# A change to a kernel

A Trainium2 kernel in raw Bass. Each change is traced through the code before it is run; then its result is given, and at the end why.

## The inputs

From the reference program:

~~~python
kernel_name = 'mk_seq_postln_d2_jaxref_r4_8d3733'
~~~

The reference program's inputs, by name, type and shape:

~~~text
L0_attn_x: float32 [16, 512, 256]
L0_attn_w_qkv: float32 [768, 256]
L0_attn_b_qkv: float32 [768]
L0_attn_w_out: float32 [256, 256]
L0_attn_b_out: float32 [256]
L0_ffn_gate_w: float32 [16, 256]
L0_ffn_w1: float32 [16, 256, 256]
L0_ffn_w2: float32 [16, 256, 256]
L0_ffn_shared_gu: float32 [512, 256]
L0_ffn_shared_down: float32 [256, 256]
L1_attn_Wq: float32 [256, 256]
L1_attn_bq: float32 [256]
L1_attn_Wk: float32 [256, 16]
L1_attn_bk: float32 [16]
L1_attn_Wv: float32 [256, 16]
L1_attn_bv: float32 [16]
L1_attn_Wo: float32 [256, 256]
L1_attn_bo: float32 [256]
L1_ffn_gate_w: float32 [8, 256]
L1_ffn_w_gate: float32 [8, 128, 256]
L1_ffn_w_up: float32 [8, 128, 256]
L1_ffn_w_down: float32 [8, 256, 128]
~~~

## The kernel

This version passes the check below. Parts that the changes do not touch are left out, as marked.

~~~python
from contextlib import ExitStack
import numpy as np
import concourse.bass as bass
from concourse import mybir
F32, F32R, BF16 = mybir.dt.float32, mybir.dt.float32r, mybir.dt.bfloat16
I32 = mybir.dt.int32
ALU, ACT, AX = mybir.AluOpType, mybir.ActivationFunctionType, mybir.AxisListType
P = 128
NB, S, D = 16, 512, 256
H, HD = 16, 16
TB = S // P
KC = D // P
HALF = HD // 2
GROUPS, GH = 4, 4
SPLITS = 3
STACK = SPLITS * HD
MAX_ROW = P - 2
LEAD = 7
# ... lines 19 to 22 left out
def at(eng, sem, value):
    if not isinstance(value, int) or value > 0:
        eng.wait_ge(sem, value)
def at_most(value, most):
    return min(value, most) if isinstance(value, int) else value
def at_alone(eng, sem, value, passed):
    at(eng, sem, value)
    if not isinstance(value, int):
        eng.sem_inc(passed, 1)
class Chain:
    def __init__(self, eng, sem, per_two):
        self.eng, self.sem, self.n, self.per_two = eng, sem, 0, per_two
    def then(self, instruction, alone=None):
        self.n = self.n + 1
        instruction.then_inc(self.sem, 1)
        if alone:
            at_alone(self.eng, self.sem, self.n, alone)
        else:
            self.eng.wait_ge(self.sem, self.n)
def over_batches(eng, body, first, looped, last, chain=None):
    lo, hi = looped
    for b in range(first, lo):
        body(b)
    before = chain.n if chain else 0
    with eng.Fori(0, (hi - lo) // 2) as i:
        if chain:
            chain.n = i * chain.per_two + before
        body(i * 2 + lo, 0)
        body(i * 2 + (lo + 1), 1)
    if chain:
        chain.n = before + (hi - lo) // 2 * chain.per_two
    for b in range(hi, last + 1):
        body(b)
def exists(b):
    return not isinstance(b, int) or 0 <= b < NB
def spread(ap, dims):
    return bass.AP(ap.tensor, ap.offset, [list(ap.ap[0])] + dims)
def product(pe, out, a, b, start=True, stop=True):
    pe.matmul(out, a[0], b[0], start=start, stop=False)
    pe.matmul(out, a[1], b[0], start=False, stop=False)
    return pe.matmul(out, a[0], b[1], start=False, stop=stop)
class WeightLoads:
    SLOTS = 4
    def __init__(self, nc, ctx):
        self.nc, self.n = nc, 0
        self.landed = [ctx.enter_context(nc.semaphore(f"weights_landed_{i}")) for i in range(self.SLOTS)]
        self.hi_done = ctx.enter_context(nc.semaphore("weights_hi"))
        self.lo_done = ctx.enter_context(nc.semaphore("weights_lo"))
    def load(self, specs, stage, constants, const_landed):
        landed, hi_done, lo_done, SLOTS, first = self.landed, self.hi_done, self.lo_done, self.SLOTS, self.n
        self.n = first + len(specs)
        jobs = list(enumerate(specs, first))
        def staged(n, like):
            dims = list(like.shape[1:])
            flat = stage[n % SLOTS][:, 0:int(np.prod(dims))]
            return flat if len(dims) == 1 else flat.rearrange("p (a b) -> p a b", a=dims[0])
        with self.nc.Block() as block:
            @block.sync
            def _(sp):
                for n, (src, hi, lo) in jobs:
                    if n - first >= SLOTS:
                        sp.wait_ge(lo_done, n - SLOTS + 1)
                    sp.dma_start(staged(n, src), src).then_inc(landed[n % SLOTS], DMA)
                for dst, src in constants:
                    sp.dma_start(dst, src).then_inc(const_landed, DMA)
                sp.wait_ge(const_landed, DMA * len(constants))
            @block.scalar
            def _(act):
                for n, (src, hi, lo) in jobs:
                    act.wait_ge(landed[n % SLOTS], DMA * (n // SLOTS + 1))
                    act.activation(hi, staged(n, src), ACT.Copy).then_inc(hi_done, 1)
            @block.vector
            def _(dve):
                for n, (src, hi, lo) in jobs:
                    dve.wait_ge(hi_done, n + 1)
                    dve.tensor_tensor(lo, staged(n, src), hi, ALU.subtract).then_inc(lo_done, 1)
def attention_layer(nc, sems, weights, passed, name, causal, x_in, x_out, w_qkv, b_qkv, w_out, b_out, tables, ident_in):
    NQ = 4 if causal else 3
    NV = 2 if causal else 1
    NE = 3 if causal else 4
    PW = 1280 if causal else TB * S
    KVH = H if causal else 1
    parts = [(0, 0, 0, 0), (1, 0, 128, 1), (1, 384, 384, 3), (2, 0, 256, 2)] if causal else [
        (kb, 0, 0, kb) for kb in range(TB)]
# ... lines 107 to 113 stand in the diff
    V_AT, XT_AT = ((4, 5), (7, 8)) if causal else ((4,), (8, 9))
    QK_AT, OT_AT, Y_AT, MAX_AT = 10, (7, 8), (11, 12), 1
    TURNS = ([("max", 0), ("max", 1), ("exp", 0), ("max", 2), ("max", 3), ("exp", 1), ("exp", 2), "sums", ("exp", 3)]
             if causal else
# ... lines 118 to 125 stand in the diff
        def sem(n):
            return nc.alloc_semaphore(name=f"{name}_{n}")
        q_dram = nc.dram_tensor(f"{name}_q_stacked", [NB, 2, HD, H, S], F32, kind="Internal").ap()
        k_dram = nc.dram_tensor(f"{name}_k_stacked", [NB, 2, HD, H, S], F32, kind="Internal").ap() if causal else None
        qs = sb("q_stack", [P, H, S], F32R)
        ks = sb("k_stack", [P, H if causal else 2, S], F32R)
        probs = sb("probs", [P, 2, GH, PW])
        vo = sb("v_ones", [P, 2, TB, KVH, 32])
        xn = sb("x_to_turn", [P, TB, D])
        xr = sb("x_residual", [P, TB, D])
        xt = [sb(f"xT_{p}", [P, KC, S], F32R) for p in ("hi", "lo")]
        qf = sb("q_projected", [P, 2, S])
        kf = sb("k_projected", [P, 2, S]) if causal else sb("k_projected", [HD, S])
        q_parts = sb("q_parts", [P, 2, 2, S], F32R)
        k_parts = sb("k_parts", [P, 2, 2, S], F32R) if causal else sb("k_parts", [HD, 2, S], F32R)
        mx = sb("row_max", [P, H * TB])
        mh = sb("max_parts", [GH * TB, 2, P], F32R)
        osb = sb("o_raw", [P, S])
        on = sb("o_normed", [P, TB, D])
        ot = [sb(f"oT_{p}", [P, KC, S], F32R) for p in ("hi", "lo")]
        den = sb("denominators", [P, 2, GH * TB])
        hb = sb("h", [P, 2, 2, D])
        stats = sb("stats", [P, 4, 6])
        mv = sb("mean_var", [P, 4, 2])
        veps = sb("var_eps", [P, 4])
        rstd = sb("rstd", [P, 4])
        mhalf = sb("minus_half", [P, 2])
        yo = sb("y_out", [P, TB, D])
        bo = sb("b_out", [P, D])
        ident = sb("identity", [P, P])
        QKC = 2 * D if causal else D + HD
        wqk = [sb(f"w_qk_{p}", [P, KC, QKC], F32R) for p in ("hi", "lo")]
        wv = [sb(f"w_v_{p}", [P, KC, VC], F32R) for p in ("hi", "lo")]
        wo = [sb(f"w_o_{p}", [P, KC, D], F32R) for p in ("hi", "lo")]
        bqk = sb("b_qk", [P, NQ])
        bv = sb("b_v", [P, VC])
        if causal:
            prods = sb("rope_products", [P, 4, S])
            rot = sb("rope_sums", [P, 2, S])
            cs = sb("cos_sin", [P, 2, S])
            mask = sb("causal_mask", [P, S], BF16)
            junk = sb("junk", [P, NM * S], BF16)
        def psum(n, banks):
            return ctx.enter_context(nc.psum_tensor(f"{name}_{n}", [P, banks, S], F32))
        m_ps = psum("ps_max", M_BANKS)
        e_ps = psum("ps_exp", E_BANKS)
        o_ps = psum("ps_o", 1)
        x0_ps = psum("ps_x0", 1)
        x1_ps = psum("ps_x1", 1)
        const_landed, const_made, ks_filled = sem("const_landed"), sem("const_made"), sem("ks_filled")
        CONSTS = 3 if causal else 2
        xn_landed, xr_landed, xr_biased = sem("xn_landed"), sem("xr_landed"), sem("xr_biased")
        q_written, k_written, max_landed = sem("q_written"), sem("k_written"), sem("max_landed")
        stack_landed = [sem(f"stack_landed_{g}") for g in range(GROUPS)]
        ks_landed, stored = sem("ks_landed"), sem("stored")
        m_scored, m_reduced, e_scored, e_exped, masked = (
            sem("m_scored"), sem("m_reduced"), sem("e_scored"), sem("e_exped"), sem("masked"))
        pv_done, o_evac, o_turned, o_normed = sem("pv_done"), sem("o_evac"), sem("o_turned"), sem("o_normed")
        mx_turned, mx_split = sem("mx_turned"), sem("mx_split")
        xt_turned, xt_hi, xt_split = sem("xt_turned"), sem("xt_hi"), sem("xt_split")
        qk_made, qk_evac, v_made, v_evac = sem("qk_made"), sem("qk_evac"), sem("v_made"), sem("v_evac")
        roped, summed = sem("roped"), sem("summed")
        q_hi, q_split, k_hi, k_split = sem("q_hi"), sem("q_split"), sem("k_hi"), sem("k_split")
        on_turned, on_hi, on_split = sem("on_turned"), sem("on_hi"), sem("on_split")
        y_made, y_evac, var_made, rstd_made, y_normed = (
            sem("y_made"), sem("y_evac"), sem("var_made"), sem("rstd_made"), sem("y_normed"))
        dve_order = sem("dve_order")
        dve_passed, pool_passed = passed
        stage = [probs.rearrange("p a b c -> p (a b c)")[:, i * 1024:(i + 1) * 1024] for i in range(WeightLoads.SLOTS)]
        weights.load([
            (w_qkv[0], *[w.rearrange("p c n -> p (c n)") for w in wqk]),
            (w_qkv[1], *[w.rearrange("p c n -> p (c n)") for w in wv]),
            (w_out, *[w.rearrange("p c n -> p (c n)") for w in wo]),
        ], stage, [(ident[:], ident_in), (bqk[:], b_qkv[0]), (bv[:], b_qkv[1]), (bo[:], b_out),
                   *([(cs[:], tables[0])] if causal else [])], const_landed)
        def x_start(b):
            x0 = (qk_evac, at_most((b + 2) * NQ, NB * NQ))
            if isinstance(b, int) and b <= 0:
                return x0, (mx_split, b + 1)
            return x0, (o_normed, (b - 1) * GROUPS + 2)
        with nc.Block() as block:
            @block.tensor
            def _(pe):
                def body(b, par=None):
                    par = b % 2 if isinstance(b, int) else par
                    free = dict(zip(("x0", "x1"), x_start(b)))
                    def bank(which, emptied):
                        at(pe, *free[which])
                        free[which] = emptied
                        return (x1_ps if which == "x1" else x0_ps)[:, 0, :]
                    for s in range(H):
                        g, j = divmod(s, GH)
                        bm, hm = (b, s + LEAD) if s + LEAD < H else (b + 1, s + LEAD - H)
                        def row_scores(*blocks):
                            if not exists(bm):
                                return
                            if hm % GH == 0 and blocks[0] == 0:
                                pe.wait_ge(stack_landed[hm // GH], (bm + 1) * (6 if causal else 3) * DMA)
                                if not causal and hm == 0:
                                    pe.wait_ge(ks_landed, (bm + 1) * 3 * DMA)
                            for qb in blocks:
# ... lines 227 to 236 stand in the diff
                        def exp_scores(i):
                            if not exists(b):
                                return
                            if i == 0 and j == 0:
                                pe.wait_ge(max_landed, (b * GROUPS + g + 1) * 2 * DMA)
                            bk, col, q0, kb = parts[i]
# ... lines 243 to 249 stand in the diff
                            if bk not in done[i + 1:]:
                                mm.then_inc(e_scored, 1)
                        def sums():
                            bp, gp = (b, g - 1) if g else (b - 1, GROUPS - 1)
                            if not exists(bp):
                                return
                            G = bp * GROUPS + gp
                            pp = par if bp is b else 1 - par
                            if j == 0:
                                if causal:
                                    pe.wait_ge(masked, (bp * H) + gp * GH + GH)
                                else:
                                    pe.wait_ge(e_exped, (bp * H + gp * GH + GH) * NE)
                                pe.wait_ge(v_evac, (bp + 1) * NV)
                                at(pe, o_evac, G)
                            kb = j
                            q0 = kb * P if causal else 0
                            c0 = start_of[kb]
                            for hh in range(GH):
                                head = gp * GH + hh if causal else 0
                                mm = pe.matmul(o_ps[32 * hh:32 * hh + 32, 0, q0:S], vo[:, pp, kb, head, :],
                                               probs[:, gp % 2, hh, c0:c0 + S - q0], start=kb == 0, stop=kb == TB - 1)
                            if j == GH - 1:
                                mm.then_inc(pv_done, 1)
                        for step in TURNS:
                            if step == "sums":
                                sums()
                            elif step[0] == "max":
                                row_scores(step[1])
                            else:
                                exp_scores(step[1])
                        if s in V_AT[:NV] and exists(b + 1):
                            i = V_AT.index(s)
                            pe.wait_ge(xt_split, (b + 2) * KC)
                            ps = bank("x0", (v_evac, (b + 1) * NV + i + 1))
                            for t in range(TB // NV):
                                for c in range(KC):
                                    tok = slice((i * (TB // NV) + t) * P, (i * (TB // NV) + t + 1) * P)
                                    mm = product(pe, ps[:, t * VC:(t + 1) * VC], [x[:, c, tok] for x in xt],
                                                 [w[:, c, :] for w in wv], c == 0, c == KC - 1)
                            mm.then_inc(v_made, 1)
                        if s in XT_AT and exists(b + 2):
                            c = XT_AT.index(s)
                            pe.wait_ge(xn_landed, (b + 3) * DMA)
                            ps = bank("x0", (xt_split, (b + 2) * KC + c + 1))
                            for t in range(TB):
                                mm = pe.transpose(ps[:, t * P:(t + 1) * P], xn[:, t, c * P:(c + 1) * P], ident[:])
                            mm.then_inc(xt_turned, 1)
                        if QK_AT <= s < QK_AT + NQ and exists(b + 2):
                            i = s - QK_AT
                            pe.wait_ge(xt_split, (b + 3) * KC)
                            ps = bank("x0", (qk_evac, (b + 2) * NQ + i + 1))
                            n = P if causal or i < 2 else HD
                            for c in range(KC):
                                mm = product(pe, ps[0:n, :], [w[:, c, i * P:i * P + n] for w in wqk],
                                             [x[:, c, :] for x in xt], c == 0, c == KC - 1)
                            mm.then_inc(qk_made, 1)
                        if s % GH == MAX_AT:
                            bt, gt = (b, g + 1) if g + 1 < GROUPS else (b + 1, 0)
                            if exists(bt):
                                pe.wait_ge(m_reduced, (bt * H + gt * GH + GH) * NM)
                                ps = bank("x1", (mx_split, bt * GROUPS + gt + 1))
                                pe.transpose(ps[0:GH * TB, 0:P], mx[:, gt * GH * TB:(gt + 1) * GH * TB],
                                             ident[:]).then_inc(mx_turned, 1)
                        if s % GH == 2:
                            bt, gt = (b, g - 2) if g >= 2 else (b - 1, g + 2)
                            if exists(bt):
                                G = bt * GROUPS + gt
                                pe.wait_ge(o_evac, G + 1)
                                ps = bank("x1", (o_normed, G + 1))
                                for t in range(TB):
                                    mm = pe.transpose(ps[:, t * P:(t + 1) * P], osb[:, t * P:(t + 1) * P], ident[:])
                                mm.then_inc(o_turned, 1)
                        if s in OT_AT and exists(b - 1):
                            c = OT_AT.index(s)
                            pe.wait_ge(o_normed, b * GROUPS)
                            ps = bank("x1", (on_split, (b - 1) * KC + c + 1))
                            for t in range(TB):
                                mm = pe.transpose(ps[:, t * P:(t + 1) * P], on[:, t, c * P:(c + 1) * P], ident[:])
                            mm.then_inc(on_turned, 1)
# ... lines 330 to 341 left out
            def _(act):
                def body(b, par=None):
                    for s in range(H):
# ... lines 345 to 352 left out
                        if exists(b):
                            if j == 0:
                                at(act, pv_done, b * GROUPS + g - 1)
                            for c in range(NE):
                                act.wait_ge(e_scored, (b * H + s) * NE + c + 1)
                                act.activation(probs[:, g % 2, j, c * S:c * S + width[c]], e_ps[:, e_bank(s, c), 0:width[c]],
                                               ACT.Exp, scale=SCALE).then_inc(e_exped, 1)
# ... lines 360 to 401 left out
            def _(dve):
                chain = Chain(dve, dve_order, 0)
                def body(b, par=None):
# ... lines 405 to 413 left out
                    def other_work(s, qb):
                        g, j = divmod(s, GH)
                        if qb == 1 and s in V_AT[:NV] and exists(b + 1):
# ... lines 417 to 423 left out
                        if qb == (3 if causal else 2) and s in XT_AT and exists(b + 2):
                            c = XT_AT.index(s)
                            dve.wait_ge(xt_hi, (b + 2) * KC + c + 1)
                            dve.tensor_tensor(xt[1][:, c, :], x0_ps[:, 0, :], xt[0][:, c, :],
                                              ALU.subtract).then_inc(xt_split, 1)
                        if qb == 1 and s % GH == MAX_AT:
                            bt, gt = (b, g + 1) if g + 1 < GROUPS else (b + 1, 0)
                            if exists(bt):
                                G = bt * GROUPS + gt
                                dve.wait_ge(mx_turned, G + 1)
                                at(dve, max_landed, G * 2 * DMA)
                                mt = x1_ps[0:GH * TB, 0, 0:P]
                                chain.then(dve.tensor_copy(mh[:, 0, :], mt))
                                dve.tensor_tensor(mh[:, 1, :], mt, mh[:, 0, :], ALU.subtract).then_inc(mx_split, 1)
                        if qb == 2 and s % GH == 2:
                            bt, gt = (b, g - 2) if g >= 2 else (b - 1, g + 2)
                            if exists(bt):
                                dve.wait_ge(o_turned, bt * GROUPS + gt + 1)
                                o4 = x1_ps[:, 0, :].rearrange("p (t h e) -> p t h e", t=TB, h=GH)
                                sums = o4[:, :, :, HD:HD + 1].rearrange("p t h e -> p t (h e)")
                                d4 = [den[:, i, :].rearrange("p (t h) -> p t h", t=TB) for i in range(2)]
                                if causal:
                                    chain.then(dve.tensor_scalar(d4[0], sums, SUM_EPS, None, ALU.add))
                                    sums = d4[0]
                                chain.then(dve.reciprocal(d4[1], sums))
                                r = spread(den[:, 1, :], [[GH, TB], [1, GH], [0, HD]])
                                o = on[:, :, gt * GH * HD:(gt + 1) * GH * HD].rearrange("p t (h d) -> p t h d", d=HD)
                                dve.tensor_tensor(o, o4[:, :, :, 0:HD], r, ALU.mult).then_inc(o_normed, 1)
                        def lo_part(parts, whole, hi_there, split):
                            dve.wait_ge(hi_there, b + 2)
                            if len(parts.shape) == 4:
                                e = qb - 2
                                ins = dve.tensor_tensor(parts[:, 1, e], whole[:, e], parts[:, 0, e], ALU.subtract)
                            else:
                                ins = dve.tensor_tensor(parts[:, 1], whole[:], parts[:, 0], ALU.subtract)
                            if qb == 3:
                                ins.then_inc(split, 1)
                        if qb >= 2 and s == 0 and exists(b + 1):
                            lo_part(q_parts, rot if causal else qf, q_hi, q_split)
                        if qb >= (2 if causal else 3) and s == 3 and exists(b + 1):
                            lo_part(k_parts, rot if causal else kf, k_hi, k_split)
                        if qb == 1 and s in OT_AT and exists(b - 1):
                            c = OT_AT.index(s)
                            dve.wait_ge(on_hi, (b - 1) * KC + c + 1)
                            dve.tensor_tensor(ot[1][:, c, :], x1_ps[:, 0, :], ot[0][:, c, :],
                                              ALU.subtract).then_inc(on_split, 1)
                        if qb in (2, 3) and s in Y_AT and exists(b - 1):
                            i = Y_AT.index(s)
                            if qb == 2:
                                dve.wait_ge(y_made, (b - 1) * 2 + i + 1)
                                at(dve, y_normed, (b - 2) * 2 + i + 1)
                                dve.wait_ge(xr_biased, b)
                                src = x1_ps[:, 0, :].rearrange("p (t d) -> p t d", t=2)
                                dve.tensor_tensor(hb[:, i], src, xr[:, 2 * i:2 * i + 2, :], ALU.add).then_inc(y_evac, 1)
                            else:
                                dve.wait_ge(y_evac, (b - 1) * 2 + i + 1)
                                dve.bn_stats(stats[:, 2 * i, :], hb[:, i, 0, :])
                                chain.then(dve.bn_stats(stats[:, 2 * i + 1, :], hb[:, i, 1, :]), dve_passed)
                                dve.bn_aggr(mv[:, 2 * i, :], stats[:, 2 * i, :])
                                chain.then(dve.bn_aggr(mv[:, 2 * i + 1, :], stats[:, 2 * i + 1, :]))
                                dve.tensor_scalar(veps[:, 2 * i:2 * i + 2],
                                                  mv[:, 2 * i:2 * i + 2, 1:2].rearrange("p t e -> p (t e)"),
                                                  LN_EPS, None, ALU.add).then_inc(var_made, 1)
                        if causal and qb == 3 and s in (13, 14) and exists(b - 1):
                            normalise(s - 13)
                    if isinstance(b, int) and b == -2:
                        dve.memset(ks[:].bitcast(F32), -1.0).then_inc(ks_filled, 1)
                    if isinstance(b, int) and b == -1:
                        dve.wait_ge(const_made, CONSTS)
                    for s in range(H):
                        bm, hm = (b, s + LEAD) if s + LEAD < H else (b + 1, s + LEAD - H)
                        for qb in range(TB):
                            if s:
                                other_work(s - 1, qb)
                            if exists(bm):
                                part, first = row_parts[qb]
                                n = (bm * H + hm) * NM + part
                                if causal:
                                    if first == 0:
                                        at(dve, m_reduced, n - NM + 1)
                                        at_alone(dve, m_scored, n + 1, dve_passed)
                                else:
# ... lines 506 to 512 stand in the diff
                                else:
                                    ins = dve.tensor_reduce(col, scores, AX.X, ALU.max)
                                if last_of_part[qb]:
                                    ins.then_inc(m_reduced, 1)
                chain.per_two = 2 * (GROUPS * (3 if causal else 2) + 2 * 2)
                over_batches(dve, body, -2, (2, 14), NB, chain)
            @block.gpsimd
            def _(pool):
                pool.memset(mhalf[:], -0.5)
                pool.memset(vo[:], 0.0).then_inc(const_made, 1)
                pool.wait_ge(const_made, 1)
                pool.memset(vo[:, :, :, :, HD:HD + 1], 1.0)
                if causal:
                    pool.memset(mask[:], 0.0).then_inc(const_made, 1)
                    pool.wait_ge(const_made, 2)
                    pool.affine_select(out=mask[:], in_=mask[:], pattern=[[-1, S]], compare_op=ALU.is_ge,
                                       fill=MASKED, base=384, channel_multiplier=1)
                pool.memset(qs[:].bitcast(F32), 0.0).then_inc(const_made, 1)
                def body(b, par=None):
                    for s in range(H):
                        g, j = divmod(s, GH)
                        if causal and exists(b):
                            at_alone(pool, e_exped, (b * H + s + 1) * NE, pool_passed)
                            for kbs, step in (((0, 1, 2), 512), ((3,), 0)):
                                starts = sorted(start_of[kb] for kb in range(TB))
                                first = 896 if len(kbs) == 1 else 0
                                dims = [[512, 3], [1, P]] if first == 0 else [[1, P]]
                                blk = spread(probs[:, g % 2, j, first:first + 1], dims)
                                pattern = [[0, 3], [1, P]] if first == 0 else [[1, P]]
                                ins = pool.affine_select(out=blk, in_=blk, pattern=pattern, compare_op=ALU.is_ge,
                                                         fill=0.0, base=0, channel_multiplier=-1)
                            ins.then_inc(masked, 1)
                        if causal:
                            for slot, which, ahead, part in ((12, 0, 2, 0), (13, 0, 2, 1), (15, 1, 2, 0), (0, 1, 1, 1)):
                                bt = b + ahead
                                if s == slot and exists(bt):
                                    src = (qf, kf)[which]
                                    if part == 0:
                                        pool.wait_ge(qk_evac, bt * NQ + 2 * which + 2)
                                        at(pool, summed, bt * 2 + which)
                                    for e in range(2):
                                        pool.tensor_tensor(prods[:, 2 * part + e, :], src[:, e, :],
                                                           cs[:, (e + part) % 2, :], ALU.mult).then_inc(roped, 1)
                            for slot, which, ahead in ((14, 0, 2), (1, 1, 1)):
                                bt = b + ahead
                                if s == slot and exists(bt):
                                    pool.wait_ge(roped, (bt * 2 + which + 1) * 4)
                                    at(pool, *((q_split, bt + 1) if which else (k_split, bt)))
                                    pool.tensor_tensor(rot[:, 0, :], prods[:, 0, :], prods[:, 1, :], ALU.subtract)
                                    pool.tensor_tensor(rot[:, 1, :], prods[:, 2, :], prods[:, 3, :],
                                                       ALU.add).then_inc(summed, 1)
                        if s == 8 and exists(b - 1):
                            pool.wait_ge(xr_landed, b * DMA)
                            pool.tensor_tensor(xr[:], xr[:], spread(bo[:], [[0, TB], [1, D]]), ALU.add).then_inc(xr_biased, 1)
                        if s in Y_AT and exists(b - 1):
                            i = Y_AT.index(s)
                            n = (b - 1) * 2 + i
                            pool.wait_ge(var_made, n + 1)
                            at(pool, y_normed, n - 1)
                            half = slice(2 * i, 2 * i + 2)
                            pool.tensor_tensor(rstd[:, half], veps[:, half], mhalf[:], ALU.pow).then_inc(rstd_made, 1)
                            if not causal:
                                at(pool, stored, (b - 1) * DMA)
                                pool.tensor_tensor(yo[:, half], hb[:, i], spread(mv[:, 2 * i:2 * i + 1, :], [[2, 2], [0, D]]),
                                                   ALU.subtract).then_inc(rstd_made, 1)
                                pool.wait_ge(rstd_made, 2 * (n + 1))
                                pool.tensor_tensor(yo[:, half], yo[:, half], spread(rstd[:, half], [[1, 2], [0, D]]),
                                                   ALU.mult).then_inc(y_normed, 1)
                over_batches(pool, body, -2, (2, 14), NB)
            @block.sync
            def _(sp):
                def rows(x, b):
                    return x[bass.ds(b, 1)].rearrange("o (t p) d -> p (o t) d", p=P)
                def body(b, par=None):
                    par = b % 2 if isinstance(b, int) else par
                    if isinstance(b, int) and b == -1:
                        sp.wait_ge(const_made, CONSTS)
                        sp.wait_ge(ks_filled, 1)
                    for s in range(H):
                        g = s // GH
                        if s % GH == MAX_AT:
                            bt, gt = (b, g + 1) if g + 1 < GROUPS else (b + 1, 0)
                            if exists(bt):
                                sp.wait_ge(mx_split, bt * GROUPS + gt + 1)
                                for r in range(2):
                                    sp.dma_start(qs[MAX_ROW + r:MAX_ROW + r + 1, gt * GH:(gt + 1) * GH, :].bitcast(F32),
# ... lines 599 to 616 left out
                        if s % GH == MAX_AT:
                            bt, gt = (b + 1, g - 1) if g else (b, GROUPS - 1)
                            if exists(bt):
# ... lines 620 to 625 left out
                                for n, (rq, rk) in enumerate(((0, 0), (0, 1), (1, 0))):
                                    for dram, stack, r in ((q_dram, qs, rq), (k_dram, ks, rk))[:2 if causal else 1]:
# ... lines 628 to 638 left out
def sorted_glu_layer(nc, sems, x_in, x_out, gate, up_w, down_w, ident_in):
# ... lines 640 to 646 left out
    PAD, SLOTS = 8, 8
# ... lines 648 to 653 left out
    with ExitStack() as ctx:
# ... lines 655 to 679 left out
        before = sb("before", [P, P], BF16)
        ones = sb("ones", [P, P], BF16)
        first = sb("first_row", [P, E])
# ... lines 683 to 746 left out
        with nc.Block() as block:
            @block.tensor
            def _(pe):
# ... lines 750 to 805 left out
                def up(i):
                    pe.wait_ge(g_split, i + 1)
                    at(pe, gated, i - 1)
                    for s in range(2):
                        for c in range(KC):
                            mm = product(pe, h_ps[:, i % 2, s * 2 * P:(s + 1) * 2 * P],
                                         [x[:, i % 2, c, s, :] for x in xt],
                                         [flat[:, bass.ds(owners[2 * i + s] + (part + c * 2 * P), 2 * P)]
                                          for part in (HI, LO)],
# ... lines 815 to 822 left out
                def down(i):
                    pe.wait_ge(h_split, i + 1)
                    at(pe, z_made, i - 1)
                    for s in range(2):
                        mm = product(pe, y_ps[:, i % 2, s * D:(s + 1) * D], [x[:, i % 2, s, :] for x in ht],
                                     [flat[:, bass.ds(owners[2 * i + s] + (part + KC * 2 * P), D)] for part in (HI, LO)])
# ... lines 829 to 908 left out
            def _(dve):
# ... lines 910 to 978 left out
                chain.then(dve.tensor_tensor(count[:], base[:], first[:], ALU.subtract))
# ... lines 980 to 1042 left out
            def _(pool):
# ... lines 1044 to 1061 left out
                pool.tensor_copy(first[:], first_i[:])
# ... lines 1063 to 1131 left out
def mixture_layer(nc, sems, x_rows_in, x_out, gate, up_w, down_w, ident_in):
# ... lines 1133 to 1140 left out
    PAD, SLOTS, YS = 8, 8, 4
    ROW, ID = D + E + 4, D + E
    SUMS = 3
# ... lines 1144 to 1154 left out
    with ExitStack() as whole:
# ... lines 1156 to 1158 left out
        with ExitStack() as experts:
# ... lines 1160 to 1164 left out
            first = per_expert("first_row", [P, E])
# ... lines 1166 to 1169 left out
            with ExitStack() as ctx:
# ... lines 1171 to 1198 left out
                before = sb("before", [P, P], BF16)
# ... lines 1200 to 1226 left out
                with nc.Block() as block:
# ... lines 1228 to 1432 left out
                    def _(pool):
# ... lines 1434 to 1447 left out
                        pool.tensor_copy(first[:], first_i[:]).then_inc(const_made, 1)
# ... lines 1449 to 1494 left out
            with ExitStack() as ctx:
# ... lines 1496 to 1514 left out
                with nc.Block() as block:
# ... lines 1516 to 1528 left out
                    def _(dve):
                        chain = Chain(dve, order, 0)
                        dve.tensor_scalar(pad_at[:], base[:], -1.0, None, ALU.add).then_inc(tables_made, 1)
                        chain.then(dve.tensor_tensor(count[:], base[:], first[:], ALU.subtract))
# ... lines 1533 to 1565 left out
            with ExitStack() as ctx:
# ... lines 1567 to 1590 left out
                with nc.Block() as block:
                    @block.tensor
                    def _(pe):
# ... lines 1594 to 1612 left out
                        def up(i):
                            pe.wait_ge(g_split, i + 1)
                            at(pe, silu_made, i - 1)
                            for s in range(2):
                                for c in range(KC):
                                    mm = product(pe, h_ps[:, i % 2, s * 2 * P:(s + 1) * 2 * P],
                                                 [x[:, i % 2, c, s, :] for x in xt],
                                                 [flat[:, bass.ds(owners[2 * i + s] + (part + c * 2 * P), 2 * P)]
                                                  for part in (HI, LO)],
# ... lines 1622 to 1631 left out
                        def down(i):
                            pe.wait_ge(h_split, i + 1)
                            at(pe, y_scaled, i - 1)
                            for s in range(2):
                                for c in range(2):
                                    mm = product(pe, y_ps[:, i % 2, s * D:(s + 1) * D], [x[:, i % 2, c, s, :] for x in hst],
                                                 [flat[:, bass.ds(owners[2 * i + s] + (part + UP + c * D), D)]
                                                  for part in (HI, LO)],
# ... lines 1640 to 1754 left out
        with ExitStack() as ctx:
            def sb(n, shape, dt=F32):
                return ctx.enter_context(nc.sbuf_tensor(f"{name}_{n}", shape, dt))
            part = sb("parts", [P, 3, SUMS, TB, D])
# ... lines 1759 to 1770 left out
            with nc.Block() as block:
# ... lines 1772 to 1781 left out
                def _(dve):
                    chain = Chain(dve, order, 0)
                    for b in range(NB):
# ... lines 1785 to 1787 left out
                        a = [part[:, b % 3, i].rearrange("p t d -> p (t d)") for i in range(SUMS)]
# ... lines 1789 to 1812 left out
                def _(sp):
                    def load(b):
                        at(sp, combined, b - 2)
                        for i, a in enumerate((x_in, shared_out, empty)):
                            sp.dma_start(part[:, b % 3, i], by_tile(a, b)).then_inc(parts_landed[b % 3], DMA)
# ... lines 1818 to 1897 left out
~~~

## The check

Each version is built for the chip and then run in the instruction-level simulator with its race detector on. The run must end, and the outputs must be finite and agree with the reference within bounds. A version can fail by a data race, a semaphore race, a deadlock, NaN or inf, wrong values, a read of memory that it has not written, or a refusal by the build. The simulator fills memory that was never written with NaN and refuses most reads of bytes that still belong to an earlier tile.

## Change 1, to the kernel above

~~~diff
--- before.py
+++ after.py
@@ -107,7 +107,7 @@
     start_of = {kb: bank * S + col for bank, col, q0, kb in parts}
     width = {0: S, 1: S, 2: 256} if causal else {kb: S for kb in range(TB)}
     VC = D if causal else HD
-    E_BANKS, M_BANKS = (2, 3) if causal else (3, 2)
+    E_BANKS, M_BANKS = 2, 3
     row_parts = [(0, 0), (0, P), (1, 0), (2, 0)] if causal else [(qb, 0) for qb in range(TB)]
     NM = row_parts[-1][0] + 1
     last_of_part = [qb == TB - 1 or row_parts[qb + 1][0] != row_parts[qb][0] for qb in range(TB)]
@@ -118,8 +118,8 @@
              [("exp", 0), ("max", 0), ("exp", 1), ("exp", 2), ("max", 1), "sums", ("max", 2), ("exp", 3), ("max", 3)])
     def e_bank(head, part):
         return (head * NE + part) % E_BANKS
-    def m_bank(part):
-        return part % M_BANKS
+    def m_bank(head, part):
+        return (head * NM + part) % M_BANKS
     with ExitStack() as ctx:
         def sb(n, shape, dt=F32):
             return ctx.enter_context(nc.sbuf_tensor(f"{name}_{n}", shape, dt))
@@ -227,10 +227,10 @@
                                 part, col = row_parts[qb]
                                 n = (bm * H + hm) * NM + part
                                 if col == 0:
-                                    at(pe, m_reduced, n - M_BANKS + 1)
+                                    at(pe, m_reduced, n if hm == 0 and part == 0 and not causal else n - M_BANKS + 1)
                                 w = (qb + 1) * P if causal else S
                                 kr = ks[0:MAX_ROW, hm, 0:w] if causal else ks[0:MAX_ROW, par if bm is b else 1 - par, :]
-                                mm = pe.matmul(m_ps[:, m_bank(part), col:col + w], qs[0:MAX_ROW, hm, qb * P:(qb + 1) * P],
+                                mm = pe.matmul(m_ps[:, m_bank(hm, part), col:col + w], qs[0:MAX_ROW, hm, qb * P:(qb + 1) * P],
                                                kr, start=True, stop=True)
                                 if last_of_part[qb]:
                                     mm.then_inc(m_scored, 1)
@@ -243,7 +243,7 @@
                             done = [p[0] for p in parts]
                             n = (b * H + s) * NE + bk
                             if bk not in done[:i]:
-                                at(pe, e_exped, n if s == 0 and bk == 0 and not causal else n - E_BANKS + 1)
+                                at(pe, e_exped, n - E_BANKS + 1)
                             kr = ks[:, s if causal else par, kb * P:(kb + 1) * P]
                             w = (S - q0) if causal else S
                             mm = pe.matmul(e_ps[:, e_bank(s, bk), col:col + w], kr, qs[:, s, q0:S], start=True, stop=True)
@@ -506,7 +506,7 @@
                                     dve.wait_ge(m_scored, n + 1)
                                 w = (qb + 1) * P if causal else S
                                 col = mx[:, hm * TB + qb:hm * TB + qb + 1]
-                                scores = m_ps[:, m_bank(part), first:first + w]
+                                scores = m_ps[:, m_bank(hm, part), first:first + w]
                                 if causal:
                                     ins = dve.tensor_tensor_reduce(junk[:, S * part + first:S * part + first + w], scores,
                                                                    mask[:, S - w:S], 1.0, MASKED, ALU.add, ALU.max, col)
~~~

### Trace

1. The hunks in order.
- `E_BANKS, M_BANKS = 2, 3`: the non-causal layer goes from 3 exp banks and 2 max banks to 2 and 3. Causal already had 2 and 3. It sizes `e_ps` and `m_ps`.
- `m_bank(head, part)` now returns `(head * NM + part) % M_BANKS`.
- PE `row_scores`: the `m_reduced` wait becomes `n` at `hm == 0 and part == 0` when not causal, otherwise `n - M_BANKS + 1`. The matmul writes `m_bank(hm, part)`.
- PE `exp_scores`: the special `n` wait at `s == 0` is gone, leaving `n - E_BANKS + 1`.
- DVE: `scores` reads `m_bank(hm, part)`.

2. Space. The tensors are `m_ps` 3, `e_ps` 2, `o_ps` 1, `x0_ps` 1 and `x1_ps` 1, each bank being S = 512 fp32 = 2048 bytes. The sum is 8 banks, equal to the 8 banks of 2 KiB that the Trainium skill's PSUM page gives. The old non-causal sum was 2+3+3 = 8. No SBUF tensor changes.

3. Does the causal layer change? `row_parts` ends in part 2, so NM = 3 and `(3 * head + part) % 3 = part` for parts 0..2, the old bank. The new wait has `not causal`, and the removed one did too. The causal layer issues the same instructions.

4. Non-causal max banks within a batch. `row_parts` is (0,0)..(3,0), so NM = 4 and each part is one matmul `w = S` wide from column 0. The local index is k = 4*hm + part and the bank is k % 3.
- hm 0: banks 0,1,2,0. hm 1 (k = 4..7): 1,2,0,1. hm 15 (k = 60..63): 0,1,2,0.
- The wait before k is `m_reduced >= n - 2`. The previous user of the bank is n - 3, and its completion brings the count to n - 2. At k = 3 the wait is 64b+1, so k = 0 is reduced. At k = 31 (bank 1) the wait covers k = 28 (bank 1).
`last_of_part` is true for every qb because the parts differ, so each reduction increments once and the counts are exact.

5. What happens at the batch seam, since 64 % 3 = 1? k = 63 of batch b sits in bank 0, and k = 0 of b+1 is bank 0 again, one trip later instead of three. The ordinary wait n - 2 would leave it open.
- k = 0: `hm == 0 and part == 0` gives wait n = 64(b+1), so k = 63 has been reduced.
- k = 1, bank 1: its last user is old k = 61, needing count 64(b+1)-2. The wait is 64(b+1)-1.
- k = 2, bank 2: its last user is old k = 62, needing 64(b+1)-1. The wait is 64(b+1).
- k = 3, bank 0: its last user is the new k = 0, needing 64(b+1)+1, and the wait is exactly that.
The seam is covered for all three banks. At batch 0, n = 0, 1, 2 give waits 0, -1, 0, which `at` skips on untouched banks. Inside the Fori n is a register expression while `hm` and `part` stay Python integers, so the choice is made at build time and is right on every trip.

6. Do reader and writer name the same bank? PE and DVE both derive `bm, hm` from `s + LEAD` and `part` from `row_parts[qb]`. DVE waits `m_scored >= n + 1` before reading `m_bank(hm, part)`, and that increment rides on the matmul. With k = 31 both use bank 1, and DVE reads after that write. PE may be writing another bank meanwhile, which the collision rule allows.

7. Exp banks. NE = 4 and E_BANKS = 2, so the bank is part % 2, and 64 per batch is even, so the sequence continues over the seam: old k = 62 and new k = 0 share bank 0. The wait at n is `e_exped >= n - 1`, meaning n - 2 is done. At the seam n = 64(b+1) waits for 64(b+1)-1, so k = 62 has been read. Dropping the special wait is consistent. ACT reads `e_bank(s, c)`, after `e_scored >= n + 1`.
For batch 0, n = 0 and 1 skip, and n = 2 waits for 1.

8. Can the tighter exp waits close a cycle? The turn order is exp0, max0, exp1, exp2, max1, sums, max2, exp3, max3. At head s, exp1 now waits for all of head s-1's exps and exp2 waits for exp0 of head s. ACT's printed gate for head s is `at(act, pv_done, b * GROUPS + g - 1)` at j = 0. That asks for sums of group g-2, which PE issued by j = 3 of group g-1. Its `e_scored` is given by exp0, issued earlier. So the printed gate cannot look forward to exp2. Sums at j = 0 waits for the earlier group's exps, whose scores are all issued. exp3 already waited on exp1's predecessor exp0 in the old version, so ACT reaching head s before PE finishes it is not new. Only exp2, max1, sums and max2 moved behind that requirement. ACT's other work (lines 345 to 352 and 360 to 401) is left out, so its waits cannot be checked.

9. Can the stricter seam wait close one? PE reaches it at s = 9, max0 (hm = 16 - 16 = 0). It needs DVE's reduction at s = 8, qb = 3, which follows `other_work(7, 0..3)`. In that range the only piece is the OT transpose at s = 7, waiting for `on_hi`. PE's s = 8 OT step already requires `on_split` from the s = 7 piece through `bank("x1", ...)`, before s = 9. The four row scores of s = 8 are issued too. Where b-1 does not exist that piece is skipped. Nothing needed lies after the wait, so it resolves.

10. Does looser pacing expose another buffer? PE may now run two parts ahead of DVE, up from one. Row scores read `qs` and `ks`, still gated by `stack_landed` and `ks_landed`. The `mx` transpose has its own wait, `m_reduced >= (bt * H + gt * GH + GH) * NM`. DVE rewrites group 0 of `mx` for b+1 at s = 9, long after it waited on `mx_turned` for group 0 of b, which PE issued at s = 13 of b-1. That order rests on its own semaphore. `probs` reuse stays under `pv_done`. Refills of `qs` by SP have their waits in left-out lines, and no counter's meaning changed.

11. Semaphore form: `m_reduced` is still raised by DVE alone and `e_exped` by ACT alone, once per index, with increasing thresholds (n-2, then n at the seam, then n-1, n). The seam pair goes 64(b+1)-3, for k = 63, to 64(b+1). No wait can be met by a different source.

12. Weighing: every bank reuse has a wait that reaches its last reader, space is exactly 8 banks and the causal layer is unchanged. The riskiest new access is the first row-score matmul of each batch into bank 0, right after k = 63 in that bank. It is closed by `n if hm == 0 and part == 0 and not causal`. The remaining doubt is ACT's unprinted waits against the earlier exp2 stall. A pass is forecast.

Verdict before the run: it passes the check (chance of passing: 88 in 100).

### Result

The version passed the check. It also gave the right result on a Trainium2 chip.

## Why change 1 passed

A near version failed with a data race:

~~~text
PsumBankConflict: PSUM bank conflict (core 0): PE WRITE(l1_ps_max) and the earlier DVE READ(l1_ps_max) both use PSUM bank 0, partitions 0-31, and nothing orders them: the earlier instruction is DVE instruction #4106 and engine PE is only synchronized with DVE instructions through #4104.
Prior Instruction I-46811 : DVE TensorReduce wait:S[l1_m_scored]>=4 out=[dt.float32@l1_row_max_set+3:[[64, 128], [1, 1]]] in=[dt.float32@l1_ps_max_set:[[1536, 128], [1, 512]]] op=AluOpType.max axis=AxisListType.X  update:S[l1_m_reduced]++1
[cut]
~~~

From that version to this one:

~~~diff
--- before.py
+++ after.py
@@ -119,6 +119,6 @@
     def e_bank(head, part):
         return (head * NE + part) % E_BANKS
-    def m_bank(part):
-        return part % M_BANKS
+    def m_bank(head, part):
+        return (head * NM + part) % M_BANKS
     with ExitStack() as ctx:
         def sb(n, shape, dt=F32):
@@ -228,8 +228,8 @@
                                 n = (bm * H + hm) * NM + part
                                 if col == 0:
-                                    at(pe, m_reduced, n - M_BANKS + 1)
+                                    at(pe, m_reduced, n if hm == 0 and part == 0 and not causal else n - M_BANKS + 1)
                                 w = (qb + 1) * P if causal else S
                                 kr = ks[0:MAX_ROW, hm, 0:w] if causal else ks[0:MAX_ROW, par if bm is b else 1 - par, :]
-                                mm = pe.matmul(m_ps[:, m_bank(part), col:col + w], qs[0:MAX_ROW, hm, qb * P:(qb + 1) * P],
+                                mm = pe.matmul(m_ps[:, m_bank(hm, part), col:col + w], qs[0:MAX_ROW, hm, qb * P:(qb + 1) * P],
                                                kr, start=True, stop=True)
                                 if last_of_part[qb]:
@@ -244,5 +244,5 @@
                             n = (b * H + s) * NE + bk
                             if bk not in done[:i]:
-                                at(pe, e_exped, n if s == 0 and bk == 0 and not causal else n - E_BANKS + 1)
+                                at(pe, e_exped, n - E_BANKS + 1)
                             kr = ks[:, s if causal else par, kb * P:(kb + 1) * P]
                             w = (S - q0) if causal else S
@@ -507,5 +507,5 @@
                                 w = (qb + 1) * P if causal else S
                                 col = mx[:, hm * TB + qb:hm * TB + qb + 1]
-                                scores = m_ps[:, m_bank(part), first:first + w]
+                                scores = m_ps[:, m_bank(hm, part), first:first + w]
                                 if causal:
                                     ins = dve.tensor_tensor_reduce(junk[:, S * part + first:S * part + first + w], scores,
~~~

In the non-causal layer `NM` is 4 and `M_BANKS` is now 3. The wait `n - M_BANKS + 1` proves only that use n - 3 has been reduced, so it is sufficient only if a bank returns no sooner than three uses later.

The near version's `part % M_BANKS` gives banks 0, 1, 2, 0 for every head, so part 3 and the next head's part 0 are adjacent uses of bank 0. The message shows this. The read waits `m_scored>=4` and writes `row_max` column 3, so it is n = 3. The message does not number the PE write, but the next use of bank 0 after n = 3 is n = 4, whose wait for count 2 reaches only n = 1. In the printed DVE order an `xt_split` subtraction (`other_work(8, 2)`) and the reduction of n = 2 stand between n = 1 and n = 3. If waits are not numbered separately, #4104 is that subtraction, which PE awaits through `bank("x0", ...)` at s = 9, before n = 4. Neither wait reaches #4106.

`(head * NM + part) % M_BANKS` moves n = 4 to bank 1. Because 64 % 3 = 1, the adjacency remains once per batch: k = 63 and the next k = 0 both use bank 0. There `n if hm == 0 and part == 0 and not causal` waits for k = 63 itself. No run without that line alone is shown (not run).

The deciding rule, that two engines must not touch one bank and quadrant unordered, comes from the message and the Trainium skill's page on PSUM. Exp banks need no seam case: 64 is even, so `n - E_BANKS + 1` covers use n - 2.

The trace in hindsight. The forecast was right, and for the right cause. Steps 4 and 5 decided it: the running index spaces bank reuse three uses apart, and the seam, where k = 63 and k = 0 share bank 0, gets the stricter wait. The near run confirms the hazard that step 4 counts away.

Step 11 is false in "with increasing thresholds": the row-score waits on `m_reduced` at the seam are 64(b+1), then 64(b+1)-1, then 64(b+1), so they drop once. This is harmless, because the drop asks for less than was already met.

Step 8 could not check ACT's left-out waits, and step 10 could not check SP's refill waits for `qs`. The simulator pass settles the doubt about a stall there for the simulator, and the correct chip run shows none in that run.

To carry over. When a rotating PSUM bank count changes, check that the bank index advances by one per use across heads as well as parts, and that where the batch total is not a multiple of the bank count the wait at the seam reaches the bank's actual last reader.
